# A change to a kernel

A Trainium2 kernel in raw Bass. Each change is traced through the code before it is run; then its result is given, and at the end why.

## The inputs

From the reference program:

~~~python
kernel_name = 'mk_vit_tower_d2_tok_img1024_r4_6803d2'
~~~

The reference program's inputs, by name, type and shape:

~~~text
x: float32 [16, 3, 96, 96]
L0_tok_W: float32 [768, 256]
L0_attn_fwd_Wz: float32 [4, 256, 256]
L0_attn_fwd_bz: float32 [4, 256]
L0_attn_fwd_Wh: float32 [4, 256, 256]
L0_attn_fwd_bh: float32 [4, 256]
L0_attn_bwd_Wz: float32 [4, 256, 256]
L0_attn_bwd_bz: float32 [4, 256]
L0_attn_bwd_Wh: float32 [4, 256, 256]
L0_attn_bwd_bh: float32 [4, 256]
L0_attn_fusion_W: float32 [256, 512]
L0_attn_fusion_b: float32 [256]
L0_attn_ln_gamma: float32 [256]
L0_attn_ln_beta: float32 [256]
L0_ffn_gate_w: float32 [8, 256]
L0_ffn_gate_up_proj: float32 [8, 2048, 256]
L0_ffn_down_proj: float32 [8, 256, 1024]
L1_attn_wq: float32 [8, 256, 64]
L1_attn_wk: float32 [8, 256, 64]
L1_attn_wv: float32 [8, 256, 64]
L1_attn_wo: float32 [8, 64, 256]
L1_attn_w_lr: float32 [256, 2]
L1_attn_w_target: float32 [256, 256]
L1_attn_w_gates: float32 [256, 8]
L1_attn_rms_w: float32 [256]
L1_ffn_ln1_g: float32 [256]
L1_ffn_ln1_b: float32 [256]
L1_ffn_w1: float32 [1024, 256]
L1_ffn_b1: float32 [1024]
L1_ffn_ln2_g: float32 [1024]
L1_ffn_ln2_b: float32 [1024]
L1_ffn_w2: float32 [256, 1024]
L1_ffn_b2: float32 [256]
~~~

## The kernel

This version passes the check below. Parts that the changes do not touch are left out, as marked.

~~~python
from contextlib import ExitStack
import concourse.bass as bass
from concourse import mybir
F32 = mybir.dt.float32
F32R = mybir.dt.float32r
ALU = mybir.AluOpType
ACT = mybir.ActivationFunctionType
AX_X = mybir.AxisListType.X
P = 128
B, S = 16, 36
T = B * S
H = 256
KH = H // P
NT = T // 2
TT = 96
JT = NT // TT
FLAT = 768
KF = FLAT // P
L = 4
UNITS = 4
STEPS = L * UNITS
E = 8
I = 1024
KI = I // P
HEADS, DH = 8, 64
AT = 2 * S
NAT = T // AT
EPS = 1e-5
RMS_EPS = 1.1920928955078125e-07
MASKED = -1e30
C = 192
CT = C // TT
PASSES = T // C
NP = E // 2
V_BZ, V_BH, V_GAM, V_BET, V_FB, V_RMS = 0, 16, 32, 34, 36, 38
V_L1G, V_L1B, V_B1, V_GB2, V_B2, V_N = 40, 42, 44, 52, 68, 70
LN_IN = 0
LN_GRU = 2
LN_MOE = 18
LN_ATT = 20
LN_MLP = 22
LN_OUT = 24
LN_ALL = 24
def tower(nc, patches, w_tok, w_gru, w_fus, vecs, w_gate, w_up, w_down, w_qkv, w_gates, w_o, w_1, w_2, out):
    with ExitStack() as ctx:
        def sb(name, shape, dt=F32):
            return ctx.enter_context(nc.sbuf_tensor(name, shape, dt))
        def sem(name):
            return ctx.enter_context(nc.semaphore(name))
        bank = ctx.enter_context(nc.psum_tensor("bank", [P, 8, 512], F32))
# ... lines 51 to 75 left out
        zz = [sb(f"zz{i}", [P, KH, NT]) for i in range(2)]
        aa = [sb(f"aa{i}", [P, KH, NT]) for i in range(2)]
        tt = [sb(f"tt{i}", [P, KH, NT]) for i in range(2)]
# ... lines 79 to 105 left out
        s_norm = sem("s_norm")
# ... lines 107 to 112 left out
        s_v = sem("s_v")
        chain = [0]
        def link(dve, ins):
            chain[0] += 1
            ins.then_inc(s_v, 1)
            dve.wait_ge(s_v, chain[0])
        def bias_column(s):
            l, _, d, _ = unit(s)
            return (l * 2 + d) * 2
        def both(x):
            return x[:].rearrange("p k t -> p (k t)")
        def unit(s):
            return s // UNITS, s % UNITS, s % 2, (s % UNITS) // 2
        def spread_place(i):
            apart = not LN_GRU <= i < LN_MOE and i < LN_OUT and i % 2 == 1
            return [bank[:, b, 0:NT] for b in ((2, 3) if apart else (5, 6))]
        def half(n):
            return slice(n * NT, (n + 1) * NT)
        def ln_source(i):
            if LN_GRU <= i < LN_MOE:
                return yy[(i - LN_GRU) % UNITS]
            return h[:, :, half(i % 2)]
        def ln_target(i):
            if LN_GRU <= i < LN_MOE:
                return yy[(i - LN_GRU) % UNITS]
            return xn[:, :, half(i % 2)]
        def affine_count(i):
            return max(0, min(i + 1, LN_MOE) - LN_GRU) + max(0, i + 1 - LN_ATT)
# ... lines 141 to 149 left out
        before = sb("before", [TT, TT])
# ... lines 151 to 154 left out
        G = [arena[0:TT, i * 6 * C:(i + 1) * 6 * C].rearrange("p (j c) -> p j c", c=C) for i in range(2)]
# ... lines 156 to 168 left out
        TURN_BANKS = (0, 1, 2, 3, 5, 6)
        s_rmx = sem("s_rmx"); s_rmt = sem("s_rmt"); s_flag = sem("s_flag"); s_rk = sem("s_rk")
        s_rbp = sem("s_rbp"); s_rb = [sem(f"s_rb{n}") for n in range(2)]; s_xtp = sem("s_xtp"); s_xt = sem("s_xt"); s_add = sem("s_add")
        NAMES = ("g", "s", "gath", "xg", "gu", "sig", "act", "dmm", "yw", "scat")
# ... lines 173 to 183 left out
        NSC = len(sc)
# ... lines 185 to 195 left out
        YB = 4
# ... lines 197 to 202 left out
        gb = sb("gb", [P, KH, 2]); gbn = sb("gbn", [P, KH])
# ... lines 204 to 252 left out
        def _(pool):
# ... lines 254 to 267 left out
            pool.affine_select(out=cmask[:], in_=cmask[:], compare_op=ALU.is_gt, fill=0.0, base=0,
                               pattern=[[1, AT]], channel_multiplier=-1).then_inc(s_const, 1)
            pool.affine_select(out=before[:], in_=before[:], compare_op=ALU.is_gt, fill=0.0, base=0,
                               pattern=[[1, TT]], channel_multiplier=-1).then_inc(s_const, 1)
# ... lines 272 to 274 left out
            def power(i):
                pool.wait_ge(s_ve, i + 1)
                if i >= 2:
                    pool.wait_ge(s_bc, i - 1)
                pool.tensor_tensor(rm[i % 2][:, 0:3], ve[i % 2][:], half_neg[0:TT, :], ALU.pow).then_inc(s_pow, 1)
            def add_input(i, ready):
                pool.wait_ge(*ready)
                if i >= 2:
                    pool.wait_ge(s_st, i - 1)
                y = ln_source(i)
                pool.tensor_tensor(ysum[i % 2], y[:, 0, :], y[:, 1, :], ALU.add).then_inc(s_pre, 1)
            def add_squares(i):
                pool.wait_ge(s_sq, i + 1)
                pool.tensor_tensor(sq[i % 2][:, 0, :], sq[i % 2][:, 0, :], sq[i % 2][:, 1, :], ALU.add).then_inc(s_pre, 1)
            def pair(i, ready, step=1):
                for n in range(2):
                    add_input(i + n, (ready, (n + 1) * step))
                    add_squares(i + n)
                for n in range(2):
                    power(i + n)
            pair(LN_IN, s_h0, 2)
            for s in range(STEPS + 2):
# ... lines 297 to 300 left out
                if s < STEPS:
                    d, y = s % 2, aa[s % 2]
                    first = 0 if d == 0 else S - 1
                    pool.wait_ge(s_clip, s + 1)
                    pool.memset(both(y)[:, first::S], 0.0).then_inc(s_edge, 1)
# ... lines 306 to 310 left out
            for n in range(2):
                i = LN_OUT + n
                pool.wait_ge(s_st, i - 1)
                to = sq[i % 2][:, 0, :]
                for m in range(1, KI):
                    pool.wait_ge(s_gsq, n * KI + m + 1)
                    if m > 1:
                        pool.wait_ge(s_acc, n * (KI - 1) + m - 1)
                    pool.tensor_tensor(to, gsq[n][:, 0, :] if m == 1 else to, gsq[n][:, m, :], ALU.add)\
                        .then_inc(s_acc, 1)
                power(i)
        @block.tensor
        def _(pe):
            def ln_sums(i, mean=mean_h):
                if mean is mean_h:
                    pe.wait_ge(s_pre, 2 * (i + 1))
                if i >= 1:
                    pe.wait_ge(s_stc, i)
                for c, src in enumerate((ysum[i % 2], sq[i % 2][:, 0, :])):
                    for j in range(JT):
                        last = pe.matmul(bank[0:TT, 4, c * JT + j:c * JT + j + 1], src[:, j * TT:(j + 1) * TT], mean[:],
                                         start=True, stop=True)
                last.then_inc(s_st, 1)
            def stay_warm(count, b=7, rows=P):
                for _ in range(count):
                    pe.matmul(bank[0:rows, b, 0:NT], zero16[:, 0:rows], zero16[:], start=True, stop=True)
            def ln_spread(i):
                pe.wait_ge(s_rm, i + 1)
                if i >= 2:
                    pe.wait_ge(s_norm, i if LN_GRU < i < LN_MOE or i > LN_OUT else i - 1)
                place = spread_place(i)
                for c in range(2):
                    for j in range(JT):
                        last = pe.matmul(place[c][:, j * TT:(j + 1) * TT],
                                         rm[i % 2][:, c * JT + j:c * JT + j + 1].broadcast_to([TT, P]),
                                         ident[0:TT, 0:TT], start=True, stop=True)
                last.then_inc(s_bc, 1)
            def ln_pair(i):
                stay_warm(10)
                ln_sums(i)
                stay_warm(9)
                ln_sums(i + 1)
                stay_warm(6)
                ln_spread(i)
                ln_spread(i + 1)
                stay_warm(10)
            for k in range(KF):
                pe.wait_ge(s_in[k], 32)
# ... lines 359 to 367 left out
            def fuse(n):
                pe.wait_ge((s_gz, s_gt)[n], STEPS)
                for k in range(4):
                    if n == 1 and k == 2:
                        stay_warm(14)
                    if k % 2 == 0:
                        pe.wait_ge(s_aff, STEPS - UNITS + 2 * n + k // 2 + 1)
                    for m in range(KH):
                        last = pe.matmul(bank[:, 2 * n + m, 0:NT], wf[:, k, m * P:(m + 1) * P],
                                         xx[2 * n + k // 2][:, k % 2, :], start=(k == 0), stop=(k == 3))
                last.then_inc(s_fus, 1)
            def products(s, g):
                l, u, d, n = unit(s)
                if g == 0:
                    if l == 0:
                        pe.wait_ge(s_norm, n + 1)
                    else:
                        pe.wait_ge(s_aff, s - UNITS + 1)
                    if u == 0:
                        pe.wait_ge(s_load[f"wg{l}"], 16)
                if s == 0 and g == 1:
                    pe.wait_ge(s_norm, 2)
                if s >= 1:
                    pe.wait_ge((s_gz, s_gt)[g], s)
                for m in range(KH):
                    for k in range(KH):
                        src = xn[:, k, half(n)] if l == 0 else xx[u][:, k, :]
                        last = pe.matmul(bank[:, 2 * g + m, 0:NT], wg[:, l, d, g, k, m * P:(m + 1) * P], src,
                                         start=(k == 0), stop=(k == KH - 1))
                last.then_inc((s_zmm, s_hmm)[g], 1)
            for s in range(STEPS + 2):
                if s < STEPS:
                    products(s, 0)
                if s == STEPS + 1:
                    stay_warm(9)
                if s >= 2:
                    ln_sums(LN_GRU + s - 2)
                if s < STEPS:
                    products(s, 1)
                if s == STEPS:
                    stay_warm(25)
                if s == STEPS + 1:
                    pe.wait_ge(s_load["wf"], 16)
                    fuse(0)
                if s >= 2:
                    ln_spread(LN_GRU + s - 2)
            fuse(1)
            ln_pair(LN_MOE)
            pe.wait_ge(s_load["wr"], 16)
            for j in range(6):
                pe.wait_ge(s_norm, LN_MOE + j // JT + 1)
                for k in range(KH):
                    last = pe.matmul(bank[0:TT, 7, j * E:(j + 1) * E], xn[:, k, j * TT:(j + 1) * TT], wr[:, k, :],
                                     start=(k == 0), stop=(k == KH - 1))
            last.then_inc(s_logit, 1)
            for j in range(6):
                for m in range(KH):
                    last = pe.transpose(bank[0:TT, TURN_BANKS[j], m * P:(m + 1) * P], xn[:, m, j * TT:(j + 1) * TT],
                                        ident[:])
                last.then_inc(s_xtp, 1)
            pe.wait_ge(s_stc, LN_MOE + 2)
            stay_warm(26, 4)
            pe.wait_ge(s_msk, 1)
            flat = lambda x: x[:].rearrange("p j e -> p (j e)")
            pe.matmul(bank[0:TT, 7, 0:6 * E], before[:], flat(msk), start=True, stop=False)
            pe.matmul(bank[0:TT, 7, 0:6 * E], ones[0:TT, 0:TT], flat(pre), start=False, stop=True).then_inc(s_rank, 1)
            stay_warm(22, 4)
            pe.wait_ge(s_xt, 6)
            pe.wait_ge(s_rk, 1)
            for j in range(6):
                last = pe.matmul(bank[0:E, j // JT, j % JT * TT:(j % JT + 1) * TT], rk[:, j, :], identr[:],
                                 start=True, stop=True)
            last.then_inc(s_rkp, 1)
            pe.wait_ge(s_rmx, 1)
            pe.transpose(bank[0:1, 7, 0:TT], rmx[:], ident[0:TT, 0:TT]).then_inc(s_rmt, 1)
            stay_warm(9, 4)
            def rank_rows():
                pe.wait_ge(s_rkt, 1)
                for q in range(2 * E):
                    e, n = q // 2, q % 2
                    if q >= 4:
                        stay_warm(1, 4)
                        pe.wait_ge(s_rb[n], q // 2 - 1)
                    pe.matmul(bank[:, q % 4, 0:NT], identr[0:E, e:e + 1].broadcast_to([E, P]), rkt[:, half(n)],
                              start=True, stop=True).then_inc(s_rbp, 1)
            def clear_output():
                for n in range(2):
                    pe.wait_ge(s_rb[n], E)
                for b in range(4):
                    pe.matmul(bank[:, b, 0:NT], zero16[:, 0:P], zero16[:], start=True, stop=False, skip_group_check=True)
            def gather(c, x, i):
                pe.wait_ge(ps[c]["g"], x + 1)
                if i != 0 or not isinstance(x, int) or x > 0:
                    pe.wait_ge(ps[c]["xg"], x)
                for m in range(KH):
                    for part in (xth, xtl):
                        for j in range(6):
                            pe.matmul(bank[:, 6, m * C:(m + 1) * C], part[:, j, m * P:(m + 1) * P], G[i][:, j, :],
                                      start=(part is xth and j == 0), stop=(part is xtl and j == 5))
                for u in range(CT):
                    for j in range(6):
                        last = pe.matmul(bank[0:TT, 6, KH * C + 2 * u:KH * C + 2 * u + 2], G[i][:, j, u * TT:(u + 1) * TT],
                                         cur[i][:, j, :], start=(j == 0), stop=(j == 5))
                last.then_inc(ps[c]["gath"], 1)
            def up(c, x, i):
                pe.wait_ge(s_upw[c][i], (x - i) * 8 + 16)
                pe.wait_ge(ps[c]["xg"], x + 1)
                for m in range(KI):
                    if m >= 2 or not (isinstance(x, int) and x == 0):
                        pe.wait_ge(ps[c]["act"], x * KI + m - 1)
                    for g in range(2):
                        for k in range(KH):
                            last = pe.matmul(bank[:, 4 + m % 2, g * 256:g * 256 + C],
                                             wup[i][:, k, g * I + m * P:g * I + (m + 1) * P], xg[i][:, k, :],
                                             start=(k == 0), stop=(k == KH - 1))
                    last.then_inc(ps[c]["gu"], 1)
            def down(c, x, i):
                pe.wait_ge(s_dnw[c][i], (x - i) * 8 + 16)
                pe.wait_ge(ps[c]["act"], (x + 1) * KI)
                if not (isinstance(x, int) and x == 0):
                    pe.wait_ge(ps[c]["yw"], x)
                for u in range(CT):
                    for k in range(KI):
                        last = pe.matmul(bank[0:TT, 7, u * H:(u + 1) * H], act[i][:, k, u * TT:(u + 1) * TT],
                                         wdn[i][:, k, :], start=(k == 0), stop=(k == KI - 1))
                last.then_inc(ps[c]["dmm"], 1)
            def scatter(c, x, i):
                pe.wait_ge(ps[c]["yw"], x + 1)
                pe.wait_ge(ps[c]["s"], x + 1)
                for m in range(KH):
                    for n in range(2):
                        for u in range(CT):
                            for part in (ywh, ywl):
                                last = pe.matmul(bank[:, 2 * m + n, 0:NT], part[:, u, m * P:(m + 1) * P],
                                                 Sm[i][:, u, half(n)], start=False, stop=False, skip_group_check=True)
                last.then_inc(ps[c]["scat"], 1)
            def experts(c):
# ... lines 505 to 524 left out
                down(c, E - 1, 1)
                stay_warm(14, 4)
                scatter(c, E - 1, 1)
            experts(0)
            pe.wait_ge(s_flag, 1)
            with pe.If(pe.value_load(flag[0:1, 0:1]) > 0):
                for c in range(1, PASSES):
                    experts(c)
            stay_warm(18)
            pe.wait_ge(s_add, 2)
            ln_pair(LN_ATT)
            pe.wait_ge(s_load["wqkv"], 16)
            pe.wait_ge(s_load["wga"], 16)
            for q in range(16):
# ... lines 539 to 541 left out
                if q == 2:
                    pe.wait_ge(s_norm, LN_ATT + 2)
                if q >= 4:
                    pe.wait_ge(s_qkc, q - 3)
# ... lines 546 to 551 left out
            pe.matmul(bank[:, 7, 0:2], ones[:], asum[:], start=True, stop=True).then_inc(s_absp, 1)
            for t in range(NAT):
                if t >= 2:
                    pe.wait_ge(s_vgc, t - 1)
                for k in range(KH):
                    pe.matmul(bank[0:AT, 2 * (t % 2), :], xn[:, k, t * AT:(t + 1) * AT], wqkv[:, k, 1024:1536],
                              start=(k == 0), stop=(k == KH - 1))
                for k in range(KH):
                    last = pe.matmul(bank[0:AT, 2 * (t % 2) + 1, 0:HEADS], xn[:, k, t * AT:(t + 1) * AT], wga[:, k, :],
                                     start=(k == 0), stop=(k == KH - 1))
                last.then_inc(s_vg, 1)
            pe.wait_ge(s_vgc, NAT)
            pe.wait_ge(s_ge, NAT)
            def scores(t):
                b = (0, 5)[t % 2]
                if t >= 2:
                    pe.wait_ge(s_scf, t - 1)
                    stay_warm(7, b, AT)
                for o in range(2):
                    pe.matmul(bank[0:AT, b + o, 0:4 * AT], identb[:], cmask4[:], start=True, stop=False,
                              skip_group_check=True)
                for e in range(HEADS):
                    r = slice(64 * (e % 2), 64 * (e % 2) + 64)
                    last = pe.matmul(bank[0:AT, b + e % 2, (e // 2) * AT:(e // 2 + 1) * AT],
                                     qt[r, e // 2, t * AT:(t + 1) * AT], kt[r, e // 2, t * AT:(t + 1) * AT],
                                     start=False, stop=True, skip_group_check=True)
                last.then_inc(s_sc, 1)
            def turn(t):
                pe.wait_ge(s_pn, t + 1)
                if t >= 1:
                    pe.wait_ge(s_pt, t)
                for e in range(HEADS):
                    last = pe.transpose(bank[0:AT, 2 + e // 4, (e % 4) * AT:(e % 4 + 1) * AT],
                                        sc[t % NSC][:, e, :], ident[0:AT, 0:AT])
                last.then_inc(s_ptp, 1)
            def values(t):
                pe.wait_ge(s_pt, t + 1)
                if t >= 2:
                    pe.wait_ge(s_oc, t - 1)
                if t == 1:
                    pe.wait_ge(s_gb, 1)
                for e in range(HEADS):
                    r = slice(64 * (e % 2), 64 * (e % 2) + 64)
                    last = pe.matmul(bank[r, (4, 7)[t % 2], (e // 2) * AT:(e // 2 + 1) * AT],
                                     vt[:, t, e * DH:(e + 1) * DH], pt[t % 2][:, (e % 2) * 4 + e // 2, :],
                                     start=True, stop=True)
                last.then_inc(s_o, 1)
            scores(0)
            scores(1)
            pe.wait_ge(s_q2, 1)
            for m in range(KH):
                for k in range(KI):
                    for part in (vh, vl):
                        last = pe.matmul(bank[:, 7, 2 * m:2 * m + 2], q2[:, k, m * P:(m + 1) * P], part[:, k, :],
                                         start=(k == 0 and part is vh), stop=(k == KI - 1 and part is vl))
            last.then_inc(s_gbp, 1)
            for t in range(NAT):
                if t + 2 < NAT:
                    scores(t + 2)
                if t >= 1:
                    values(t - 1)
                turn(t)
            values(NAT - 1)
            pe.wait_ge(s_load["wo"], 16)
            pe.wait_ge(s_oc, NAT)
            for n in range(2):
                for m in range(KH):
                    for k in range(4):
                        last = pe.matmul(bank[:, 2 * n + m, 0:NT], wo[:, k, m * P:(m + 1) * P],
                                         ot[:, k, half(n)], start=(k == 0), stop=(k == 3))
                last.then_inc(s_wo, 1)
            ln_pair(LN_MLP)
            pe.wait_ge(s_stc, LN_MLP + 2)
            stay_warm(10, 4)
            def hidden(q):
                n, m = q // KI, q % KI
                if m == 0:
                    pe.wait_ge(s_xs, n + 1)
                if q >= 2:
                    pe.wait_ge(s_gel, q - 1)
                for k in range(KH):
                    for part in (xh[n], xl[n]):
                        last = pe.matmul(bank[:, m % 2, 0:NT], q1[:, k, m * P:(m + 1) * P], part[:, k, :],
                                         start=(k == 0 and part is xh[n]), stop=(k == KH - 1 and part is xl[n]))
                last.then_inc(s_u, 1)
            def outward(q):
                n, k = q // KI, q % KI
                pe.wait_ge(s_ys, q + 1)
                if q == 0:
                    pe.wait_ge(s_norm, LN_MLP + 2)
                if q == KI:
                    stay_warm(10)
                    pe.wait_ge(s_fin, 1)
                yh_, yl_ = yh[q % YB], yl[q % YB]
                for m in range(KH):
                    for part in (yh_, yl_):
                        last = pe.matmul(bank[:, 2 + m, 0:NT], q2[:, k, m * P:(m + 1) * P], part,
                                         start=(k == 0 and part is yh_), stop=(k == KI - 1 and part is yl_))
                last.then_inc(s_w2, 1)
            def close(n):
                stay_warm(10)
                pe.wait_ge(s_acc, (n + 1) * (KI - 1))
                pe.wait_ge(s_accy, (n + 1) * (KI - 1))
                ln_sums(LN_OUT + n, mean_i)
            for q in range(2 * KI):
                hidden(q)
                if 2 <= q < KI + 2:
                    outward(q - 2)
                if q == KI + 1:
                    close(0)
                    stay_warm(14)
                    ln_spread(LN_OUT)
                if q >= KI + 4:
                    outward(q - 4)
            close(1)
            for q in range(2 * KI - 4, 2 * KI):
                outward(q)
            ln_spread(LN_OUT + 1)
            stay_warm(14)
            for n in range(2):
                pe.wait_ge(s_fin, n + 1)
                for j in range(JT):
                    t = n * JT + j
                    if t >= 2:
                        pe.wait_ge(s_trc, t - 1)
                    for m in range(KH):
# ... lines 678 to 681 left out
        def _(sc_):
            def squares(i, ready):
                sc_.wait_ge(*ready)
                if i >= 2:
                    sc_.wait_ge(s_st, i - 1)
                sc_.activation(sq[i % 2][:], ln_source(i), ACT.Square).then_inc(s_sq, 1)
            def affine(i, gain, shift):
                sc_.wait_ge(s_norm, i + 1)
                for m in range(KH):
                    if LN_GRU <= i < LN_MOE:
                        src, dst = yy[(i - LN_GRU) % UNITS][:, m, :], xx[(i - LN_GRU) % UNITS][:, m, :]
                    else:
                        src = dst = xn[:, m, half(i % 2)]
                    last = sc_.activation(dst, src, ACT.Identity, scale=vec[:, gain + m:gain + m + 1],
                                          bias=vec[:, shift + m:shift + m + 1] if shift is not None else 0.0)
                last.then_inc(s_aff, 1)
            for i in range(2):
# ... lines 699 to 701 left out
            for s in range(STEPS + 3):
                if 1 <= s <= STEPS:
                    c = bias_column(s - 1)
                    sc_.wait_ge(s_hmm, s)
                    for m in range(KH):
                        last = sc_.activation(tt[(s - 1) % 2][:, m, :], bank[:, 2 + m, 0:NT], ACT.Tanh,
                                              bias=vec[:, V_BH + c + m:V_BH + c + m + 1])
                    last.then_inc(s_gt, 1)
                if s >= 3:
                    affine(LN_GRU + s - 3, V_GAM, V_BET)
                if s < STEPS:
# ... lines 713 to 716 left out
                    for m in range(KH):
                        sc_.activation(aa[s % 2][:, m, :], bank[:, m, 0:NT], ACT.Sigmoid, scale=-1.0,
                                       bias=nbz[:, c + m:c + m + 1])
                        last = sc_.activation(zz[s % 2][:, m, :], bank[:, m, 0:NT], ACT.Sigmoid,
                                              bias=vec[:, V_BZ + c + m:V_BZ + c + m + 1])
                    last.then_inc(s_gz, 1)
# ... lines 723 to 732 left out
            def rank_rows():
                for e in range(E):
                    sc_.wait_ge(s_rbp, 2 * e + 1)
                    sc_.activation(rkb[:, e, half(0)], bank[:, 2 * e % 4, 0:NT], ACT.Copy).then_inc(s_rb[0], 1)
            def gathered(c, x, i):
                sc_.wait_ge(ps[c]["gath"], x + 1)
                if not (isinstance(x, int) and x < 2):
                    sc_.wait_ge(ps[c]["gu"], (x - 1) * KI)
                    sc_.wait_ge(ps[c]["yw"], x - 1)
                sc_.activation(wsl2[i][:], bank[0:TT, 6, KH * C:KH * C + 2 * CT].rearrange("p (u c) -> p u c", c=2),
                               ACT.Copy)
                sc_.activation(xg[i], bank[:, 6, 0:KH * C].rearrange("p (k t) -> p k t", t=C), ACT.Copy)\
                   .then_inc(ps[c]["xg"], 1)
            def sigmoids(c, x, i):
                for m in range(KI):
                    sc_.wait_ge(ps[c]["gu"], x * KI + m + 1)
                    if m >= 2 or not (isinstance(x, int) and x == 0):
                        sc_.wait_ge(ps[c]["act"], x * KI + m - 1)
                    sc_.activation(sg[m % 2], bank[:, 4 + m % 2, 0:C], ACT.Sigmoid).then_inc(ps[c]["sig"], 1)
            def experts(c):
                gathered(c, 0, 0)
                if c == 0:
                    rank_rows()
                sigmoids(c, 0, 0)
                with sc_.Fori(0, NP - 1) as pair:
                    for i in (1, 0):
                        gathered(c, pair * 2 + 2 - i, i)
                        sigmoids(c, pair * 2 + 2 - i, i)
                gathered(c, E - 1, 1)
                sigmoids(c, E - 1, 1)
# ... lines 763 to 778 left out
            for q in range(16):
                n, c, m = q // 8, q % 8 // 4, q % 4
                sc_.wait_ge(s_qk, q + 1)
                sc_.activation((qt, kt)[c][:, m, half(n)], bank[:, q % 4, 0:NT], ACT.Copy,
                               scale=DH ** -0.5 if c == 0 else 1.0).then_inc(s_qkc, 1)
            for t in range(NAT):
                sc_.wait_ge(s_vg, t + 1)
                sc_.activation(gex[:, t, :], bank[0:AT, 2 * (t % 2) + 1, 0:HEADS], ACT.Exp, scale=-1.0).then_inc(s_ge, 1)
                sc_.activation(vt[:, t, :], bank[0:AT, 2 * (t % 2), :], ACT.Copy).then_inc(s_vgc, 1)
            def keep_out(t):
                sc_.wait_ge(s_o, t + 1)
                sc_.activation(ot[:, :, t * AT:(t + 1) * AT],
                               bank[:, (4, 7)[t % 2], 0:4 * AT].rearrange("p (e t) -> p e t", e=4),
                               ACT.Copy).then_inc(s_oc, 1)
            for t in range(NAT + 1):
                if t < NAT:
                    sc_.wait_ge(s_scf, t + 1)
                    sc_.activation(sc[t % NSC][:], sc[t % NSC][:], ACT.Exp).then_inc(s_ex, 1)
                if t >= 1:
                    sc_.wait_ge(s_ptp, t)
                    if t >= 3:
                        sc_.wait_ge(s_o, t - 2)
                    sc_.activation(pt[(t - 1) % 2][:].rearrange("p (b e) t -> p b (e t)", b=2),
                                   bank[0:AT, 2:4, 0:4 * AT], ACT.Copy).then_inc(s_pt, 1)
                if t >= 2:
                    keep_out(t - 2)
            keep_out(NAT - 1)
            for n in range(2):
                squares(LN_MLP + n, (s_ha, n + 1))
            for n in range(2):
                affine(LN_MLP + n, V_L1G, V_L1B)
            def mean_part(n):
                sc_.wait_ge(s_gb, 1)
                sc_.wait_ge(s_bc, LN_OUT + n + 1)
                if n == 1:
                    sc_.wait_ge(s_norm, LN_OUT + 1)
                for m in range(KH):
                    last = sc_.activation(zz[1][:, m, :], bank[:, 6, 0:NT], ACT.Identity, scale=gb[:, m, 0:1],
                                          bias=gbn[:, m:m + 1])
                last.then_inc(s_mg, 1)
            for n in range(2):
                for m in range(KI):
                    q = n * KI + m
                    if q == KI + 4:
                        mean_part(0)
                    sc_.wait_ge(s_u, q + 1)
                    sc_.activation(gy[n][:, m, :], bank[:, m % 2, 0:NT], ACT.Gelu, scale=wsi[:, 0:1],
                                   bias=vec[:, V_B1 + m:V_B1 + m + 1]).then_inc(s_gel, 1)
                    sc_.wait_ge(s_gel, q + 1)
                    sc_.activation(gsq[n][:, m, :], gy[n][:, m, :], ACT.Square).then_inc(s_gsq, 1)
            mean_part(1)
            for t in range(6):
                sc_.wait_ge(s_tr, t + 1)
                sc_.activation(oc[:, t, :], bank[0:TT, t % 2, 0:H], ACT.Copy).then_inc(s_trc, 1)
        @block.vector
        def _(dve):
            dve.memset(ones[:], 1.0).then_inc(s_vconst, 1)
            dve.memset(mean_h[:], 1.0 / H).then_inc(s_vconst, 1)
            dve.memset(mean_i[:], 1.0 / I).then_inc(s_vconst, 1)
            dve.memset(asum[:], 0.0).then_inc(s_vconst, 1)
            dve.wait_ge(s_load["vec"], 16)
            dve.tensor_scalar(nbz[:], vec[:, V_BZ:V_BZ + 16], -1.0, None, ALU.mult).then_inc(s_vconst, 1)
            def ln_var(i):
                e2 = {LN_ATT: RMS_EPS, LN_MLP: EPS}.get(i - i % 2)
                stat_, msq_, var_, ve_ = (x[i % 2] for x in (stat, msq, var, ve))
                dve.wait_ge(s_st, i + 1)
                dve.tensor_copy(stat_[:], bank[0:TT, 4, 0:6]).then_inc(s_stc, 1)
                dve.wait_ge(s_stc, i + 1)
                link(dve, dve.tensor_tensor(msq_[:], stat_[:, 0:3], stat_[:, 0:3], ALU.mult))
                link(dve, dve.tensor_tensor(var_[:], stat_[:, 3:6], msq_[:], ALU.subtract))
                if e2 is None:
                    dve.tensor_scalar(ve_[:], var_[:], 0.0, EPS, ALU.max, ALU.add).then_inc(s_ve, 1)
                else:
                    link(dve, dve.tensor_scalar(var_[:], var_[:], 0.0, 1.0 + e2, ALU.max, ALU.mult))
                    dve.tensor_scalar(ve_[:], var_[:], e2 * EPS, None, ALU.add).then_inc(s_ve, 1)
            def ln_root(i):
                x = rm[i % 2]
                dve.wait_ge(s_pow, i + 1)
                dve.tensor_tensor(x[:, 3:6], stat[i % 2][:, 0:3], x[:, 0:3], ALU.mult).then_inc(s_rm, 1)
            def ln_norm(i):
                dve.wait_ge(s_bc, i + 1)
                src, dst = ln_source(i), ln_target(i)
                root, shift = [x.rearrange("p (o t) -> p o t", o=1).broadcast_to([P, KH, NT]) for x in spread_place(i)]
                link(dve, dve.tensor_tensor(dst, src, root, ALU.mult))
                dve.tensor_tensor(dst, dst, shift, ALU.subtract).then_inc(s_norm, 1)
            def ln_pair(i):
                for n in range(2):
                    ln_var(i + n)
                for n in range(2):
                    ln_root(i + n)
                for n in range(2):
                    ln_norm(i + n)
            dve.wait_ge(s_const, 12)
            dve.tensor_copy(identr[:], ident[0:TT, 0:TT])
            dve.tensor_copy(identb[:], ident[0:AT, 0:AT])
            dve.tensor_copy(cmask4[:].rearrange("p (e t) -> p e t", e=4),
                            cmask[:].rearrange("p (o t) -> p o t", o=1).broadcast_to([AT, 4, AT])).then_inc(s_vconst, 1)
            for n in range(2):
                for m in range(KH):
# ... lines 878 to 880 left out
            for s in range(STEPS + 3):
                i = LN_GRU + s - 3
                if s >= 3:
                    dve.wait_ge(s_bc, i + 1)
                    scaled = dve.tensor_tensor(ln_target(i), ln_source(i),
                                               bank[:, 5:6, 0:NT].broadcast_to([P, KH, NT]), ALU.mult)
                    scaled.then_inc(s_v, 1)
                    chain[0] += 1
                    scaled = chain[0]
                if 1 <= s <= STEPS:
                    l, u, d, n = unit(s - 1)
                    z, a, t, y = zz[(s - 1) % 2], aa[(s - 1) % 2], tt[(s - 1) % 2], yy[u]
                    dve.wait_ge(s_gt, s)
                    dve.tensor_tensor(z[:], z[:], t[:], ALU.mult).then_inc(s_v, 1)
                    chain[0] += 1
                    taken = chain[0]
                if s >= 3:
                    dve.wait_ge(s_v, scaled)
                    dve.tensor_tensor(ln_target(i), ln_target(i), bank[:, 6:7, 0:NT].broadcast_to([P, KH, NT]),
                                      ALU.subtract).then_inc(s_norm, 1)
                if 1 <= s <= STEPS:
                    dve.wait_ge(s_v, taken)
                    dve.wait_ge(s_edge, s)
                    if s >= 5:
                        dve.wait_ge(s_aff, s - 4)
                    to = y if l == 0 else t
                    rev = slice(None) if d == 0 else slice(None, None, -1)
                    scan = dve.tensor_tensor_scan(both(to)[:, rev], both(a)[:, rev], both(z)[:, rev], 0.0,
                                                  ALU.mult, ALU.add)
                    if l == 0:
                        scan.then_inc(s_y, 1)
                    else:
                        scan.then_inc(s_v, 1)
                        chain[0] += 1
# ... lines 915 to 922 left out
                if s < STEPS:
                    dve.wait_ge(s_gz, s + 1)
                    dve.tensor_scalar(aa[s % 2][:], aa[s % 2][:], 1e-8, 1.0, ALU.max, ALU.min).then_inc(s_clip, 1)
            for n in range(2):
                dve.wait_ge(s_fus, n + 1)
# ... lines 928 to 933 left out
            def over(x):
                return x.broadcast_to([TT, 6, E])
            lg = bank[0:TT, 7, 0:6 * E].rearrange("p (j e) -> p j e", e=E)
            dve.wait_ge(s_logit, 1)
            link(dve, dve.tensor_reduce(mx1[:], lg, AX_X, ALU.max))
            dve.tensor_tensor(pr[:], lg, over(mx1[:]), ALU.subtract).then_inc(s_max, 2)
            dve.wait_ge(s_exp, 1)
            link(dve, dve.tensor_reduce(mx1[:], pr[:], AX_X, ALU.add))
            link(dve, dve.reciprocal(mx1[:], mx1[:]))
            link(dve, dve.tensor_tensor(pr[:], pr[:], over(mx1[:]), ALU.mult))
            dve.wait_ge(s_const, 12)
            prefer = ranks[0:TT, :].rearrange("p (o e) -> p o e", o=1).broadcast_to([TT, 6, E])
            def rows_low(j):
                dve.wait_ge(s_xh, j + 1)
                dve.tensor_tensor(xtl[:, j, :], bank[0:TT, TURN_BANKS[j], 0:H], xth[:, j, :].bitcast(F32),
                                  ALU.subtract).then_inc(s_xt, 1)
            def beside(ins, j):
                chain[0] += 1
                ins.then_inc(s_v, 1)
                rows_low(j)
                dve.wait_ge(s_v, chain[0])
# ... lines 955 to 966 left out
            for j in range(1, 6):
                ins = dve.tensor_tensor(pre[:, j, :], pre[:, j - 1, :], msk[:, j - 1, :], ALU.add)
                link(dve, ins) if j < 5 else ins.then_inc(s_msk, 1)
            beside(dve.tensor_tensor(den[:], top[:, 0, :], top[:, 1, :], ALU.add), 0)
            dve.wait_ge(s_rank, 1)
# ... lines 972 to 983 left out
            def rank_rows():
                dve.wait_ge(s_rkp, 1)
                dve.tensor_copy(rkt[:].rearrange("p (n t) -> p n t", n=2), bank[0:E, 0:2, 0:NT]).then_inc(s_rkt, 1)
                dve.wait_ge(s_rmt, 1)
                link(dve, dve.tensor_reduce(rone[:], bank[0:1, 7, 0:TT], AX_X, ALU.max))
                dve.tensor_scalar(flag[:], rone[:], float(C) + 0.5, None, ALU.is_gt).then_inc(s_flag, 1)
                for e in range(E):
                    dve.wait_ge(s_rbp, 2 * e + 2)
                    dve.tensor_copy(rkb[:, e, half(1)], bank[:, (2 * e + 1) % 4, 0:NT]).then_inc(s_rb[1], 1)
                dve.wait_ge(s_rb[0], E)
            dve.wait_ge(s_rk, 1)
            def matrix_g(c, x, i):
                if not (isinstance(x, int) and x < 2):
                    dve.wait_ge(ps[c]["gath"], x - 1)
                dve.tensor_copy(cur[i][:], combs[:, :, x, :].bitcast(F32))
                dve.tensor_tensor(G[i],
                                  slot_row[:, c * C:(c + 1) * C].rearrange("p (o s) -> p o s", o=1).broadcast_to([TT, 6, C]),
                                  rk[:, :, x].bitcast(F32).rearrange("p (j o) -> p j o", o=1).broadcast_to([TT, 6, C]),
                                  ALU.is_equal).then_inc(ps[c]["g"], 1)
            def matrix_s(c, x, i):
                if not (isinstance(x, int) and x < 2):
                    dve.wait_ge(ps[c]["scat"], x - 1)
                for u in range(CT):
                    last = dve.tensor_scalar(Sm[i][:, u, :], rkb[0:TT, x, :], slot_col[:, c * CT + u:c * CT + u + 1], None,
                                             ALU.is_equal)
                last.then_inc(ps[c]["s"], 1)
            def activate(c, x, i):
                if not (isinstance(x, int) and x < 2):
                    dve.wait_ge(ps[c]["dmm"], x - 1)
                for m in range(KI):
                    dve.wait_ge(ps[c]["sig"], x * KI + m + 1)
                    dve.tensor_tensor(gt[m % 2], bank[:, 4 + m % 2, 0:C], sg[m % 2], ALU.mult).then_inc(s_vact[c], 1)
                    dve.wait_ge(s_vact[c], x * KI + m + 1)
                    dve.tensor_tensor(act[i][:, m, :], bank[:, 4 + m % 2, 256:256 + C], gt[m % 2],
                                      ALU.mult).then_inc(ps[c]["act"], 1)
            def outputs(c, x, i):
                dve.wait_ge(ps[c]["xg"], x + 1)
# ... lines 1021 to 1025 left out
                for u in range(CT):
                    dve.tensor_scalar(ywh[:, u, :], bank[0:TT, 7, u * H:(u + 1) * H], wsum[:, u:u + 1], None,
                                      ALU.mult).then_inc(s_vy[c], 1)
                for u in range(CT):
                    dve.wait_ge(s_vy[c], x * (1 + CT) + 2 + u)
                    last = dve.scalar_tensor_tensor(out=ywl[:, u, :], in0=bank[0:TT, 7, u * H:(u + 1) * H],
                                                    scalar=wsum[:, u:u + 1], in1=ywh[:, u, :].bitcast(F32),
                                                    op0=ALU.mult, op1=ALU.subtract)
                last.then_inc(ps[c]["yw"], 1)
            def experts(c):
# ... lines 1036 to 1064 left out
            dve.wait_ge(s_absp, 1)
            link(dve, dve.tensor_scalar(wsi[:], bank[:, 7, 0:2], 1.0 / (H * I), 1e-5, ALU.mult, ALU.max))
            link(dve, dve.reciprocal(ws[:], wsi[:]))
            link(dve, dve.reciprocal(wsi[:], ws[:]))
            for c, (w, q) in enumerate(((w1, q1), (w2, q2))):
                flat = w.rearrange("p k n -> p (k n)")
                dve.tensor_scalar(qtmp[:, 0, :], flat, ws[:, c:c + 1], -0.5, ALU.mult, ALU.is_lt).then_inc(s_v, 1)
                dve.tensor_scalar(qtmp[:, 1, :], flat, ws[:, c:c + 1], 0.5, ALU.mult, ALU.is_gt).then_inc(s_v, 1)
                chain[0] += 2
                dve.wait_ge(s_v, chain[0])
                ins = dve.tensor_tensor(q[:].rearrange("p k n -> p (k n)"), qtmp[:, 1, :], qtmp[:, 0, :], ALU.subtract)
                link(dve, ins)
            gbv = vec[:, V_GB2:V_GB2 + 16].rearrange("p (k c) -> p k c", c=2)
            link(dve, dve.tensor_copy(vh[:], gbv))
            dve.tensor_tensor(vl[:], gbv, vh[:].bitcast(F32), ALU.subtract).then_inc(s_q2, 1)
            def softmax_in(t):
                dve.wait_ge(s_sc, t + 1)
                if t >= NSC:
                    dve.wait_ge(s_ptp, t - NSC + 1)
                x, b = sc[t % NSC], (0, 5)[t % 2]
                s4 = bank[0:AT, b:b + 2, 0:4 * AT].rearrange("p b (e t) -> p b e t", e=4)
                link(dve, dve.tensor_reduce(rmax[t % 2][:].rearrange("p (b e) -> p b e", b=2), s4, AX_X, ALU.max))
                dve.tensor_tensor(x.rearrange("p (b e) t -> p b e t", b=2), s4,
                                  rmax[t % 2][:].rearrange("p (b e o) -> p b e o", b=2, o=1).broadcast_to([AT, 2, 4, AT]),
                                  ALU.subtract).then_inc(s_scf, 1)
            def softmax_out(t):
                x = sc[t % NSC]
                dve.wait_ge(s_ex, t + 1)
                link(dve, dve.tensor_reduce(rsum[:], x[:], AX_X, ALU.add))
                link(dve, dve.scalar_tensor_tensor(out=rden[:], in0=gex[:, t, :], scalar=1.0, in1=rsum[:],
                                                   op0=ALU.add, op1=ALU.mult))
                link(dve, dve.reciprocal(rden[:], rden[:]))
                dve.tensor_tensor(x[:], x[:], rden[:].rearrange("p (e o) -> p e o", o=1).broadcast_to([AT, HEADS, AT]),
                                  ALU.mult).then_inc(s_pn, 1)
            softmax_in(0)
            dve.wait_ge(s_gbp, 1)
            link(dve, dve.tensor_scalar(gb[:], bank[:, 7, 0:4].rearrange("p (m c) -> p m c", c=2), wsi[:, 1:2],
                                        None, ALU.mult))
            for m in range(KH):
                link(dve, dve.tensor_tensor(gb[:, m, 1:2], gb[:, m, 1:2], vec[:, V_B2 + m:V_B2 + m + 1], ALU.add))
            dve.tensor_scalar(gbn[:], gb[:, :, 1], -1.0, None, ALU.mult).then_inc(s_gb, 1)
            for t in range(NAT):
                if t + 1 < NAT:
                    softmax_in(t + 1)
                softmax_out(t)
            for n in range(2):
                dve.wait_ge(s_wo, n + 1)
                dve.tensor_tensor(h[:, :, half(n)], bank[:, 2 * n:2 * n + 2, 0:NT], h[:, :, half(n)],
                                  ALU.add).then_inc(s_ha, 1)
            ln_pair(LN_MLP)
            for n in range(2):
                dve.wait_ge(s_aff, affine_count(LN_MLP + n))
                link(dve, dve.tensor_copy(xh[n], xn[:, :, half(n)]))
                dve.tensor_tensor(xl[n], xn[:, :, half(n)], xh[n].bitcast(F32), ALU.subtract).then_inc(s_xs, 1)
            def split_hidden(q):
                n, k = q // KI, q % KI
                dve.wait_ge(s_gel, q + 1)
                if q >= YB:
                    dve.wait_ge(s_w2, q - YB + 1)
                g2 = vec[:, V_GB2 + 2 * k:V_GB2 + 2 * k + 1]
                high = dve.tensor_scalar(yh[q % YB], gy[n][:, k, :], g2, None, ALU.mult)
                high.then_inc(s_v, 1)
                chain[0] += 1
                if k >= 1:
                    to, i = ysum[n], LN_OUT + n
                    if k == 1:
                        dve.wait_ge(s_st, i - 1)
                    else:
                        dve.wait_ge(s_accy, n * (KI - 1) + k - 1)
                    dve.tensor_tensor(to, gy[n][:, 0, :] if k == 1 else to, gy[n][:, k, :], ALU.add).then_inc(s_accy, 1)
                dve.wait_ge(s_v, chain[0])
                dve.scalar_tensor_tensor(out=yl[q % YB], in0=gy[n][:, k, :], scalar=g2, in1=yh[q % YB].bitcast(F32),
                                         op0=ALU.mult, op1=ALU.subtract).then_inc(s_ys, 1)
            def close(n):
                dve.wait_ge(s_w2, (n + 1) * KI)
                dve.wait_ge(s_bc, LN_OUT + n + 1)
                tmp, tmp2, root = zz[0], zz[1], aa[0]
                link(dve, dve.tensor_copy(root[:, 0, :], bank[:, 5, 0:NT]))
                link(dve, dve.scalar_tensor_tensor(out=tmp[:], in0=bank[:, 2:4, 0:NT], scalar=wsi[:, 1:2],
                                                   in1=root[:, 0:1, :].broadcast_to([P, KH, NT]), op0=ALU.mult, op1=ALU.mult))
                dve.wait_ge(s_mg, n + 1)
                dve.tensor_tensor(tmp[:], tmp[:], tmp2[:], ALU.subtract).then_inc(s_norm, 1)
                dve.wait_ge(s_norm, LN_OUT + n + 1)
                dve.tensor_tensor(h[:, :, half(n)], h[:, :, half(n)], tmp[:], ALU.add).then_inc(s_fin, 1)
            for q in range(2 * KI):
                split_hidden(q)
                if q == KI + 1:
                    ln_var(LN_OUT)
                    ln_root(LN_OUT)
                    close(0)
            ln_var(LN_OUT + 1)
            ln_root(LN_OUT + 1)
            close(1)
def kernel(**inputs):
    import numpy as np
    import concourse.bacc as bacc
    from concourse.bass_utils import run_bass_kernel_spmd
    a = {k: np.asarray(v) for k, v in inputs.items()}
    c = np.ascontiguousarray
    px = a["x"].reshape(B, 3, 6, 16, 6, 16).transpose(0, 1, 3, 5, 2, 4).reshape(T, FLAT)
    def cols(v):
        return v.reshape(-1, P).T
    gru = np.stack([np.stack([a[f"L0_attn_{d}_W{g}"] for g in "zh"], 1) for d in ("fwd", "bwd")], 1)
    bias = [np.stack([a["L0_attn_fwd_b" + g], a["L0_attn_bwd_b" + g]], 1) for g in "zh"]
    gb2 = np.stack([cols(a["L1_ffn_ln2_g"]), cols(a["L1_ffn_ln2_b"])], 2).reshape(P, 16)
    vecs = np.concatenate([cols(bias[0]), cols(bias[1]), cols(a["L0_attn_ln_gamma"]), cols(a["L0_attn_ln_beta"]),
                           cols(a["L0_attn_fusion_b"]), cols(a["L1_attn_rms_w"]), cols(a["L1_ffn_ln1_g"]),
                           cols(a["L1_ffn_ln1_b"]), cols(a["L1_ffn_b1"]), gb2, cols(a["L1_ffn_b2"])], 1)
    qkv = np.concatenate([a[f"L1_attn_w{n}"].transpose(1, 0, 2).reshape(H, HEADS * DH) for n in "qkv"], 1)
    arrays = {
        "patches": px.T, "w_tok": a["L0_tok_W"], "w_gru": gru.transpose(0, 1, 2, 4, 3),
        "w_fus": a["L0_attn_fusion_W"].T, "vecs": vecs, "w_gate": a["L0_ffn_gate_w"].T,
        "w_up": a["L0_ffn_gate_up_proj"].transpose(0, 2, 1), "w_down": a["L0_ffn_down_proj"].transpose(0, 2, 1),
        "w_qkv": qkv, "w_gates": a["L1_attn_w_gates"][:, [0, 2, 4, 6, 1, 3, 5, 7]], "w_o": a["L1_attn_wo"].reshape(HEADS * DH, H),
        "w_1": a["L1_ffn_w1"].T, "w_2": a["L1_ffn_w2"].T,
    }
    arrays = {k: c(v) for k, v in arrays.items()}
    nc = bacc.Bacc("TRN2", target_bir_lowering=False, num_devices=1)
    args = [nc.dram_tensor(k, v.shape, mybir.dt.from_np(v.dtype), kind="ExternalInput").ap() for k, v in arrays.items()]
    out = nc.dram_tensor("tower_out", (T, H), F32, kind="ExternalOutput").ap()
    tower(nc, *args, out)
    r = run_bass_kernel_spmd(nc, [arrays], core_ids=[0])
    return r.results[0]["tower_out"].reshape(B, S, H)
~~~

## The check

Each version is built for the chip and then run in the instruction-level simulator with its race detector on. The run must end, and the outputs must be finite and agree with the reference within bounds. A version can fail by a data race, a semaphore race, a deadlock, NaN or inf, wrong values, a read of memory that it has not written, or a refusal by the build. The simulator fills memory that was never written with NaN and refuses most reads of bytes that still belong to an earlier tile.

## Change 1, to the kernel above

~~~diff
--- before.py
+++ after.py
@@ -442,6 +442,7 @@
             pe.transpose(bank[0:1, 7, 0:TT], rmx[:], ident[0:TT, 0:TT]).then_inc(s_rmt, 1)
             stay_warm(9, 4)
             def rank_rows():
+                stay_warm(4, 4)
                 pe.wait_ge(s_rkt, 1)
                 for q in range(2 * E):
                     e, n = q // 2, q % 2
@@ -596,8 +597,10 @@
                                      vt[:, t, e * DH:(e + 1) * DH], pt[t % 2][:, (e % 2) * 4 + e // 2, :],
                                      start=True, stop=True)
                 last.then_inc(s_o, 1)
+            stay_warm(8, 2)
             scores(0)
             scores(1)
+            stay_warm(8, 2)
             pe.wait_ge(s_q2, 1)
             for m in range(KH):
                 for k in range(KI):
@@ -611,7 +614,10 @@
                 if t >= 1:
                     values(t - 1)
                 turn(t)
+                if t + 2 >= NAT:
+                    stay_warm(8, (0, 5)[t % 2], AT)
             values(NAT - 1)
+            stay_warm(8, 5)
             pe.wait_ge(s_load["wo"], 16)
             pe.wait_ge(s_oc, NAT)
             for n in range(2):
@@ -641,7 +647,7 @@
                     pe.wait_ge(s_norm, LN_MLP + 2)
                 if q == KI:
                     stay_warm(10)
-                    pe.wait_ge(s_fin, 1)
+                    pe.wait_ge(s_norm, LN_OUT + 1)
                 yh_, yl_ = yh[q % YB], yl[q % YB]
                 for m in range(KH):
                     for part in (yh_, yl_):
@@ -810,10 +816,8 @@
             def mean_part(n):
                 sc_.wait_ge(s_gb, 1)
                 sc_.wait_ge(s_bc, LN_OUT + n + 1)
-                if n == 1:
-                    sc_.wait_ge(s_norm, LN_OUT + 1)
                 for m in range(KH):
-                    last = sc_.activation(zz[1][:, m, :], bank[:, 6, 0:NT], ACT.Identity, scale=gb[:, m, 0:1],
+                    last = sc_.activation((zz, tt)[n][1][:, m, :], bank[:, 6, 0:NT], ACT.Identity, scale=gb[:, m, 0:1],
                                           bias=gbn[:, m:m + 1])
                 last.then_inc(s_mg, 1)
             for n in range(2):
@@ -1135,25 +1139,30 @@
                 dve.wait_ge(s_v, chain[0])
                 dve.scalar_tensor_tensor(out=yl[q % YB], in0=gy[n][:, k, :], scalar=g2, in1=yh[q % YB].bitcast(F32),
                                          op0=ALU.mult, op1=ALU.subtract).then_inc(s_ys, 1)
-            def close(n):
+            def take_product(n):
                 dve.wait_ge(s_w2, (n + 1) * KI)
                 dve.wait_ge(s_bc, LN_OUT + n + 1)
-                tmp, tmp2, root = zz[0], zz[1], aa[0]
+                tmp, root = zz[0] if n == 0 else tt[0], aa[n]
                 link(dve, dve.tensor_copy(root[:, 0, :], bank[:, 5, 0:NT]))
-                link(dve, dve.scalar_tensor_tensor(out=tmp[:], in0=bank[:, 2:4, 0:NT], scalar=wsi[:, 1:2],
-                                                   in1=root[:, 0:1, :].broadcast_to([P, KH, NT]), op0=ALU.mult, op1=ALU.mult))
+                dve.scalar_tensor_tensor(out=tmp[:], in0=bank[:, 2:4, 0:NT], scalar=wsi[:, 1:2],
+                                         in1=root[:, 0:1, :].broadcast_to([P, KH, NT]), op0=ALU.mult,
+                                         op1=ALU.mult).then_inc(s_norm, 1)
+            def close(n):
+                tmp, tmp2 = (zz, tt)[n]
+                dve.wait_ge(s_norm, LN_OUT + n + 1)
                 dve.wait_ge(s_mg, n + 1)
-                dve.tensor_tensor(tmp[:], tmp[:], tmp2[:], ALU.subtract).then_inc(s_norm, 1)
-                dve.wait_ge(s_norm, LN_OUT + n + 1)
+                link(dve, dve.tensor_tensor(tmp[:], tmp[:], tmp2[:], ALU.subtract))
                 dve.tensor_tensor(h[:, :, half(n)], h[:, :, half(n)], tmp[:], ALU.add).then_inc(s_fin, 1)
             for q in range(2 * KI):
                 split_hidden(q)
                 if q == KI + 1:
                     ln_var(LN_OUT)
                     ln_root(LN_OUT)
-                    close(0)
+                    take_product(0)
             ln_var(LN_OUT + 1)
+            close(0)
             ln_root(LN_OUT + 1)
+            take_product(1)
             close(1)
 def kernel(**inputs):
     import numpy as np
~~~

### Trace

1. The diff, in order.
- PE `rank_rows`: adds `stay_warm(4, 4)`, writing bank 4, columns 0:288.
- PE, around `scores(0)` and `scores(1)`: two `stay_warm(8, 2)`, writing bank 2.
- PE t loop: for t = 6, 7 a `stay_warm` on bank 0 or 5, 72 rows.
- PE after `values(NAT - 1)`: `stay_warm(8, 5)`.
- PE `outward(KI)`: the wait `s_fin` >= 1 becomes `s_norm` >= 25.
- ScalarE `mean_part`: drops the wait `s_norm` >= 25 for n = 1, and writes zz[1] or tt[1].
- DVE: `close` is split into `take_product` and `close`; buffers zz, tt, aa[n]; semaphores `s_norm`, `s_v`, `s_fin`; new order at the tail.

2. `stay_warm(4, 4)`. Could a reader of bank 4 still be active? `pe.wait_ge(s_stc, LN_MOE + 2)` precedes earlier fills of bank 4, so the statistics copies are done, and `stay_warm(9, 4)` stands just before the definition. The body already has `stay_warm(1, 4)` at q = 4, before that trip's `s_rb` wait, with only `s_rkt` ahead of it. The call site is in `experts`, partly left out. The printed gather uses bank 6, and the expert that fills bank 4 through `up` must also live with the fills already in `rank_rows`. No new reader appears on the printed lines.

3. `stay_warm(8, 2)` before `scores(0)`. Bank 2 last held the value products of odd t, and earlier the q/k products. PE has waited `s_vgc` >= 8 and `s_ge` >= 8, so every ScalarE copy of banks 0 to 3 has finished, the q/k copies lying earlier on that strict FIFO queue. The second fill comes before `turn(0)`, the next writer of bank 2, whose transposes overwrite what they use. Between the two, nobody reads bank 2: `softmax_in` reads banks 0, 1 or 5, 6.

4. Fills in the t loop, NAT = 576/72 = 8. At t = 6 the fill goes to bank 0, which held scores(6). `turn(6)` has waited `s_pn` >= 7, produced by `softmax_out(6)`. That waits `s_ex` >= 7, from an Exp that waited `s_scf` >= 7, the increment on the last read of banks 0 and 1. So the read is ordered before the fill. DVE may be working on scores(7), but those are in banks 5 and 6. At t = 7 the same chain with 8 frees bank 5. The fill's 72 rows and 288 columns match the existing fill in `scores`, so operand shapes are legal.

5. `stay_warm(8, 5)` writes all 128 rows. Rows beyond 72 were last read by the LN_ATT normalisation; PE waited `s_norm` >= LN_ATT + 2 at q = 2. Later, the LN_MLP spread rewrites bank 5 with start=True before anyone reads it. Nothing is lost.

6. Count of `s_norm`. Normalisation i raises it to i + 1, so 24 precedes LN_OUT. `take_product(0)` gives 25 and `take_product(1)` gives 26; `close` no longer raises it. In `close(0)` the wait is 25, in `close(1)` 26. All increments are from DVE, and `close(0)` precedes `take_product(1)`, so 25 can only mean the first product.

7. `outward(KI)`, q = 8: it overwrites banks 2 and 3. The reader is the `scalar_tensor_tensor` with `in0=bank[:, 2:4, 0:NT]`, whose own completion raises `s_norm` to 25. The Trainium skill's PSUM page states that an increment attached to the engine instruction fires on its completion, so the wait covers the read.

8. Does the earlier 25 let `ln_spread(25)` overwrite bank 6 under `mean_part(0)`? Formerly 25 came after `s_mg` >= 1; now it does not. `ln_spread(25)` however also has `pe.wait_ge(s_rm, i + 1)`, 26. That increment is in `ln_root(LN_OUT + 1)`, placed after `close(0)`, which contains `dve.wait_ge(s_mg, n + 1)`. DVE therefore cannot issue the root before `mean_part(0)` has finished reading bank 6. Bank 5's read, the root copy, is linked ahead of the product, so 25 covers it.

9. The removed ScalarE wait guarded zz[1] against the subtract of n = 0. `mean_part(1)` now writes tt[1], so that hazard has no object. Its read of bank 6 is after `s_bc` >= 26. The name pairs agree: n = 0 uses zz[0], zz[1], aa[0]; n = 1 uses tt[0], tt[1], aa[1]. The first two of each are written before `close(n)` reads them, through `s_norm` and `s_mg`.

10. Could tt[0], tt[1] or aa[1] also back a live view such as `yh`, `xh` or `gy`? The definitions are left out. At `s_bc` >= 26 PE has passed all `hidden` and `outward` matmuls, and `outward(15)` waited `s_ys` >= 16, so DVE's splits are over; `close(1)` on PE waited `s_acc` >= 14, so the Pool sums are too. Both `take_product(1)` and `mean_part(1)` wait for that. zz[0] and zz[1] are now read in `close(0)` after the loop; in the window between, the printed code names no other writer of them. An unseen alias cannot be settled here, but the large temporary views of this stage are dead by the time of the new writes.

11. DVE ordering inside the new functions. The root copy is linked; the product is awaited by `s_norm`; the subtract is linked; the add raises `s_fin`. Every same-engine read after write has its semaphore.

12. Deadlock at the middle: at q = 9 DVE needs `s_st` 25, `s_bc` 25 and `s_w2` 8. PE issues outward(7), then `close(0)` and `ln_spread(24)` at q = 9, so all arrive. DVE then runs split 10 to 15 without waiting for ScalarE's `mean_part(0)`, which sits before Gelu 12 and needs only `s_gb` and `s_bc` 25. split(12) needs `s_w2` 9, from outward(8) at PE's q = 12, which needs `s_ys` 9 and `s_norm` 25, both available.

13. Tail: `ln_var(25)` needs `s_st` 26, which PE gives in `close(1)` before outward 12. `close(0)` needs `s_mg` 1; `ln_root(25)` needs `s_pow` 26, which Pool gives after `s_ve` 26. PE spreads, then `take_product(1)` gets `s_w2` 16 and `s_bc` 26, and `s_mg` 2 follows. No cycle forms.

14. `s_fin` 1 now comes late, but PE asks for it only at the output transposes, after `ln_spread(25)`. ScalarE reads those results from banks 0 and 1, clear of banks 2, 3 and 5 that `take_product(1)` may still read. `close(1)` writes only half 1 of h while half 0 is transposed.

15. No fault was found. The riskiest new access is the overwrite of bank 6 by `ln_spread(25)` after the weaker `s_norm` 25; it is closed by `dve.wait_ge(s_mg, n + 1)` in `close(0)` ahead of `ln_root(LN_OUT + 1)`. The remaining doubt is the left-out definitions. The forecast is a pass.

Verdict before the run: it passes the check (chance of passing: 88 in 100).

### Result

The version passed the check.

## Why change 1 passed

A near version failed with a data race:

~~~text
PsumBankConflict: PSUM bank conflict (core 0): PE WRITE(bank) and the earlier DVE READ(bank) both use PSUM bank 7, partitions 0-31, and nothing orders them: the earlier instruction is DVE instruction #489 and engine PE is only synchronized with DVE instructions through #488.
Prior Instruction I-6368 : DVE TensorScalarPtr wait:S[s_absp]>=1 out=[dt.float32@wsi_set:[[2, 128], [1, 2]]] in=[dt.float32@bank_set+3584:[[4096, 128], [1, 2]], 0.000003814697265625, 0.00001] op0=AluOpType.mult reverse0=False op1=AluOpType.max reverse1=False apply_transpose=False is_tensor_scalar_addr=False is_scalar_tensor_tensor=False is_tensor_tensor_scan=False negate_second_output=False  update:S[s_v]++1
[cut]
~~~

From that version to this one:

~~~diff
--- before.py
+++ after.py
@@ -598,8 +598,8 @@
                                      start=True, stop=True)
                 last.then_inc(s_o, 1)
-            stay_warm(8)
+            stay_warm(8, 2)
             scores(0)
             scores(1)
-            stay_warm(8)
+            stay_warm(8, 2)
             pe.wait_ge(s_q2, 1)
             for m in range(KH):
~~~

The easiest break is the two fills around `scores(0)` and `scores(1)`. Nothing on PE's path there waits for DVE's read of bank 7, which is `link(dve, dve.tensor_scalar(wsi[:], bank[:, 7, 0:2], ...))` behind `s_absp`. PE's waits `s_vgc` >= 8 and `s_ge` >= 8 come from ScalarE. The near version called `stay_warm(8)`, whose default is `b=7`. Its message names a PE write of bank 7 against that read, DVE #489, with PE synchronised only through #488. The pair differs by `stay_warm(8, 2)` alone; likely the first fill collides, since the PE instruction is cut.

Bank 2 is safe. Its last readers are ScalarE copies of the value products, the last covered by `s_vgc` >= 8, and `turn(0)` writes it before anyone reads it again. PE's next printed write to bank 7 is the `q2` product, behind `pe.wait_ge(s_q2, 1)`; DVE raises `s_q2` after the linked `wsi` read.

The deciding rule comes from the message and the Trainium skill's PSUM page: two engines need an order per bank and quadrant, whatever the columns.

The other risk, `ln_spread(25)` over bank 6, is closed by `dve.wait_ge(s_mg, n + 1)` in `close(0)` before `ln_root(LN_OUT + 1)`. Removing it was not run.

On a chip. No chip run of this version is shown, and a pass in the simulator leaves that open.

The trace in hindsight. The forecast was right. Step 3 decided it for the fills the near version got wrong, by listing bank 2's readers and the next writer; step 8 closed bank 6.

Step 12 is false in "DVE then runs split 10 to 15 without waiting for ScalarE's `mean_part(0)`": `split_hidden(12)` waits `s_gel` >= 13, and ScalarE issues Gelu 12 only after `mean_part(0)`. No cycle follows, since `mean_part(0)` needs only `s_gb` and `s_bc` >= 25, both given earlier. Step 4 is also off, harmlessly, in "DVE may be working on scores(7)": `softmax_in(7)` stands before `softmax_out(6)` on DVE's in-order queue, so `s_pn` >= 7 already covers it.

Steps 2 and 10 rested on left-out lines (the `rank_rows` call in `experts`, the buffer definitions), and step 14 partly on the left-out transposes. The pass settles these doubts for the simulator only.

To carry over. When filler matmuls are added to keep PE busy, take the bank each one writes, defaults included, and find the wait on PE that covers that bank's last reader on every other engine.
